# A change to a kernel

A Trainium2 kernel in raw Bass. Each change is traced through the code before it is run; then its result is given, and at the end why.

## The inputs

From the reference program:

~~~python
kernel_name = 'mk_prb_d1_jaxref_r4_1847a7'
~~~

The reference program's inputs, by name, type and shape:

~~~text
L0_attn_x: float32 [8, 512, 512]
L0_attn_time_decay: float32 [512]
L0_attn_time_first: float32 [512]
L0_attn_tm_k: float32 [512]
L0_attn_tm_v: float32 [512]
L0_attn_tm_r: float32 [512]
L0_attn_tm_g: float32 [512]
L0_attn_Wr: float32 [512, 512]
L0_attn_Wk: float32 [512, 512]
L0_attn_Wv: float32 [512, 512]
L0_attn_Wg: float32 [512, 512]
L0_attn_Wo: float32 [512, 512]
L0_attn_ln_g: float32 [512]
L0_attn_ln_b: float32 [512]
L0_ffn_w_norm: float32 [512]
L0_ffn_w_router: float32 [512, 32]
L0_ffn_w_gate: float32 [32, 512, 352]
L0_ffn_w_up: float32 [32, 512, 352]
L0_ffn_w_down: float32 [32, 352, 512]
L0_ffn_sw_gate: float32 [512, 1408]
L0_ffn_sw_up: float32 [512, 1408]
L0_ffn_sw_down: float32 [1408, 512]
L0_ffn_w_shared_gate: float32 [512, 1]
~~~

## The kernel

This version passes the check below. Parts that the changes do not touch are left out, as marked.

~~~python
from contextlib import ExitStack
import concourse.bass as bass
import numpy as np
from concourse import mybir
F32 = mybir.dt.float32
F32R = mybir.dt.float32r
BF16 = mybir.dt.bfloat16
U32 = mybir.dt.uint32
ALU = mybir.AluOpType
ACT = mybir.ActivationFunctionType
AX = mybir.AxisListType
P = 128
B, T, C = 8, 512, 512
KC = C // P
NT = T // P
E, TOPK, CAP = 32, 4, 256
# ... lines 17 to 26 left out
K_, V_, R_, G_, O_ = range(5)
# ... lines 28 to 36 left out
class Steps:
# ... lines 38 to 41 left out
    def step(self, ins):
        ins.then_inc(self.sem, 1)
# ... lines 44 to 49 left out
    def link(self, ins):
        self.step(ins)
        self.join()
    def end(self):
        assert self.n == self.per, (self.n, self.per)
def attention_stage(nc, keep, d):
    with ExitStack() as ctx:
# ... lines 57 to 75 left out
        token_id = const[:, 2 * P + E:2 * P + E + NT]
        before = sb("before", [P, P], BF16)
# ... lines 78 to 82 left out
        xnT = sb("xnT", [P, 2, KC, T + 1])
        xx = sb("xx", [P, KC, T])
        zT = sb("zT", [P, 2, 2, KC, P], F32R)
        mixf = sb("mixf", [P, 2, T])
        mix = sb("mix", [P, KC, 2, T], F32R)
        ek = sb("ek", [P, KC, T])
        ekv = sb("ekv", [P, KC, T])
        sr = sb("sr", [P, KC, T])
        a_sum = sb("a_sum", [P, T + 1])
        b_sum = sb("b_sum", [P, T + 1])
        den = sb("den", [P, T])
        evac = sb("evac", [P, 4, T])
        att = sb("att", [P, 2, 2, T], F32R)
# ... lines 96 to 108 left out
        chosen = sb("chosen", [P, NT, E], BF16)
        seen = sb("seen", [P, NT + 1, E], BF16)
# ... lines 111 to 128 left out
        w_loaded = [sem(f"w_loaded{i}") for i in range(5)]
        w_hi, w_lo = sem("w_hi"), sem("w_lo")
# ... lines 131 to 135 left out
        xn_turned, z_turned = sem("xn_turned"), sem("z_turned")
        xnT_made, zh_made, zl_made = sem("xnT_made"), sem("zh_made"), sem("zl_made")
        z_stored = [sem(f"z_stored{i}") for i in range(2)]
        zT_stored = [sem(f"zT_stored{i}") for i in range(2)]
        o_stored = [sem(f"o_stored{i}") for i in range(2)]
        scores_made, sh_made, rexp_made = sem("scores_made"), sem("sh_made"), sem("rexp_made")
        route_step, slot_made, rec_made = sem("route_step"), sem("slot_made"), sem("rec_made")
        lg_low = sem("lg_low")
        lg_made, chosen_made, pos_made, pos_read = sem("lg_made"), sem("chosen_made"), sem("pos_made"), sem("pos_read")
        scattered = sem("scattered")
        xx_made, mix_made, hi_made, lo_made, mix_used = (sem("xx_made"), sem("mix_made"), sem("hi_made"),
                                                         sem("lo_made"), sem("mix_used"))
        k_done, v_done, r_done, g_done, o_done = (sem(f"{n}_done") for n in "kvrgo")
        proj_done = [k_done, v_done, r_done, g_done, o_done]
        scales_kept = sem("scales_kept")
# ... lines 151 to 158 stand in the diff
            with eng.Fori(0, B // 2 - 1) as h:
                one_round(h * 2 + 1, 1, True, True)
                one_round(h * 2 + 2, 0, True, True)
            one_round(B - 1, 1, False, True)
        @block.sync
        def _(sp):
            def load_x(b, j):
                wait(sp, xn_made, b * NT + j + 1 - NT)
                sp.dma_start(x_in[:, j, :], d["x_tile"](b, j)).then_inc(x_loaded[j], 16)
            def store_z(b, j):
                sp.wait_ge(z_made, b * NT + j + 1)
                sp.dma_start(d["z_tile"](b, j), z[:, j % 2, :]).then_inc(z_stored[j % 2], 16)
            def store_zT(b, j):
                sp.wait_ge(zl_made, b * NT + j + 1)
                sp.dma_start(d["zT_tile"](b, j), zT[:, j % 2].bitcast(F32)).then_inc(zT_stored[j % 2], 16)
            def store_o(b, j):
                sp.wait_ge(o_made, b * NT + j + 1)
                sp.dma_start(d["o_tile"](b, j), evac[:, j, :]).then_inc(o_stored[j % 2], 16)
            sp.dma_start(const[:], d["const"]).then_inc(c_loaded, 16)
            for i, name in enumerate(("tm_k", "tm_v", "tm_r", "tm_g")):
                sp.dma_start(tm[:, i, :], d[name].rearrange("(p k) -> p k", k=KC)).then_inc(c_loaded, 16)
            with nc.allow_non_contiguous_dma(reason="512 values once"):
                for i, name in enumerate(("time_decay", "time_first")):
                    sp.dma_start(u_in[:, i, :], d[name].rearrange("(m p) -> p m", p=P)).then_inc(c_loaded, 16)
                sp.dma_start(wr_in[:, :, E:E + 1],
                             d["w_shared_gate"].rearrange("(p k) n -> p k n", k=KC)).then_inc(c_loaded, 16)
            sp.dma_start(wr_in[:, :, 0:E], d["w_router"].rearrange("(p k) n -> p k n", k=KC)).then_inc(c_loaded, 16)
            sp.dma_start(norm_w[:], d["w_norm"].rearrange("(o c) -> o c", o=1).to_broadcast([P, C])).then_inc(c_loaded, 16)
# ... lines 187 to 193 stand in the diff
            for pair in ((0, 1), (2, 3)):
                for j in pair:
# ... lines 196 to 205 stand in the diff
                        load_x(b + 1, j)
                    for j in (0, 1):
                        store_z(b + 1, j)
                    for j in (0, 1):
                        store_zT(b + 1, j)
                    for j in (2, 3):
                        store_z(b + 1, j)
# ... lines 213 to 218 stand in the diff
            rounds(sp, one_round)
            for j in range(NT):
                store_o(B - 1, j)
            for i in range(2):
                sp.wait_ge(z_stored[i], 16 * B * NT // 2)
                sp.wait_ge(zT_stored[i], 16 * B * NT // 2)
                sp.wait_ge(o_stored[i], 16 * B * NT // 2)
        @block.gpsimd
        def _(pool):
            pows = Steps(pool, pow_step, POWS)
            def norm_scales(b):
                wait(pool, scales_kept, b)
                wait(pool, z_made, b * NT)
                wait_apart(pool, (setup_pool, 6), stats_step, (b + 1) * STATS)
                mean, var = mv[:, :, 0], mv[:, :, 1]
                rstd, shift = scales[:, 0:NT], scales[:, NT:2 * NT]
                pows.round(b)
                pows.link(pool.tensor_scalar(var_eps[:], var, EPS, None, ALU.add))
                pows.link(pool.tensor_tensor(rstd, var_eps[:], mhalf[:], ALU.pow))
                pows.step(pool.tensor_tensor(shift, mean, rstd, ALU.mult))
                pows.step(pool.tensor_tensor(var_eps[:], rstd, rstd, ALU.mult))
                pows.join_apart((setup_pool, 6))
                pows.step(pool.tensor_scalar(shift, shift, -1.0, None, ALU.mult))
                pows.step(pool.tensor_tensor(var_eps[:], var_eps[:], var, ALU.mult))
                pows.join_apart((setup_pool, 6))
                pows.link(pool.tensor_scalar(var_eps[:], var_eps[:], EPS_RMS, None, ALU.add))
                pows.step(pool.tensor_tensor(r2[:], var_eps[:], mhalf[:], ALU.pow))
                pows.end()
            def shift_difference(b, half, k):
                if k == 0:
                    pool.wait_ge(xnT_made, (b + 1) * NT)
                wait(pool, mix_made, b * 16 - 3 + k)
                pool.tensor_tensor(xx[:, k, :], xnT[:, half, k, 0:T], xnT[:, half, k, 1:T + 1],
                                   ALU.subtract).then_inc(xx_made, 1)
            def mix_lo(b, i, k):
                n = b * 16 + i * 4 + k
                pool.wait_ge(hi_made, n + 1)
                pool.tensor_tensor(mix[:, k, 1, :], mixf[:, k % 2, :], mix[:, k, 0, :].bitcast(F32),
                                   ALU.subtract).then_inc(lo_made, 1)
            def scatter(b, first, last):
                if first == 0:
                    wait_apart(pool, (setup_pool, 6), slot_made, b + 1)
                for at in range(first, last):
                    pool.indirect_dma_start(
# ... lines 263 to 268 stand in the diff
                                   ALU.subtract).then_inc(al_made, 1)
            pool.memset(zero_tab[:], 0).then_inc(setup_pool, 1)
            pool.memset(mhalf[:], -0.5).then_inc(setup_pool, 1)
            pool.memset(ones[:], 1.0).then_inc(setup_pool, 1)
            pool.memset(seen[:], 0.0).then_inc(setup_pool, 1)
            pool.memset(a_sum[:, 0:1], 0.0).then_inc(setup_pool, 1)
            pool.memset(b_sum[:, 0:1], 0.0).then_inc(setup_pool, 1)
            pool.wait_ge(setup_pool, 6)
            norm_scales(0)
            for k in range(KC):
                shift_difference(0, 0, k)
            for k in range(KC):
                mix_lo(0, K_, k)
            pool.wait_ge(table_zeroed, 16)
            def one_round(b, half, more, before):
                mix_lo(b, V_, 0)
                mix_lo(b, V_, 1)
                if more:
                    norm_scales(b + 1)
                mix_lo(b, V_, 2)
                mix_lo(b, V_, 3)
                if before:
                    att_lo(b - 1, 0)
                    att_lo(b - 1, 1)
                for k in range(KC):
                    mix_lo(b, R_, k)
                scatter(b, 0, 2)
                if before:
                    att_lo(b - 1, 2)
                    att_lo(b - 1, 3)
                scatter(b, 2, 8)
                mix_lo(b, G_, 0)
                scatter(b, 8, 10)
                mix_lo(b, G_, 1)
                scatter(b, 10, 11)
                mix_lo(b, G_, 2)
                if more:
                    for k in range(KC - 1):
                        shift_difference(b + 1, 1 - half, k)
                mix_lo(b, G_, 3)
                if more:
                    mix_lo(b + 1, K_, 0)
                    shift_difference(b + 1, 1 - half, KC - 1)
                for k in range(1, KC):
# ... lines 313 to 318 stand in the diff
            pool.wait_ge(scattered, 16 * B * NT * TOPK)
        @block.scalar
        def _(act):
            def make_xn(b, j):
                n = b * NT + j
                if j == 0:
                    act.wait_ge(pow_step, (b + 1) * POWS)
                act.wait_ge(x_loaded[j], (b + 1) * 16)
                wait(act, xn_turned, n - 1)
                wait(act, z_made, n - 1)
                act.activation(xn[:, j % 2, :], x_in[:, j, :], ACT.Identity, bias=scales[:, NT + j:NT + j + 1],
                               scale=scales[:, j:j + 1]).then_inc(xn_made, 1)
            def keep_turned(b, half, j):
                n = b * NT + j
                act.wait_ge(xn_turned, n + 1)
                turned = ta[:].rearrange("p (k t) -> p k t", k=KC)
                if j == 0:
                    act.activation(xnT[:, half, :, 0:1], turned[:, :, 1:2], ACT.Copy)
                act.activation(xnT[:, half, :, 1 + j * P:1 + (j + 1) * P], turned, ACT.Copy).then_inc(xnT_made, 1)
                act.wait_ge(z_turned, n + 1)
                wait(act, scores_made, n - 1)
                wait(act, zl_made, n - 1)
                wait(act, zT_stored[j % 2], (b * 2 + j // 2) * 16)
                act.activation(zT[:, j % 2, 0], tz[j % 2][:].rearrange("p (k t) -> p k t", k=KC),
                               ACT.Copy).then_inc(zh_made, 1)
# ... lines 344 to 351 left out
            def exp_k(b, m):
                act.wait_ge(k_done, b * 4 + m + 1)
                wait(act, wkv_step, b * WKV - (WKV - 6 * m - 4))
                act.activation(ek[:, m, :], pj[m][:], ACT.Exp).then_inc(ek_made, 1)
            def gate_r(b, m):
                act.wait_ge(r_done, b * 4 + m + 1)
                wait(act, al_made, b * 4)
                act.activation(sr[:, m, :], pj[m][:], ACT.Sigmoid).then_inc(sr_made, 1)
            def gate_g(b, m):
                act.wait_ge(g_done, b * 4 + m + 1)
                wait(act, o_stored[m % 2], b * 32)
                act.activation(evac[:, m, :], pj[m][:], ACT.Sigmoid).then_inc(sg_made, 1)
            def route_exp(b):
                act.wait_ge(sh_made, b + 1)
                wait(act, rec_made, b)
                act.activation(ex[:], sh[:], ACT.Exp).then_inc(rexp_made, 1)
            def att_hi(b, m):
                act.wait_ge(att_made, b * 4 + m + 1)
                if m >= 2:
                    act.wait_ge(att_used, b * 3 + m - 1)
                act.activation(att[:, m % 2, 0, :], sr[:, m, :], ACT.Copy).then_inc(ah_made, 1)
            def keep_o(b, j):
                act.wait_ge(o_done, b * 4 + j + 1)
                act.wait_ge(gate_made, (b + 1) * 4)
                act.activation(evac[:, j, :], pj[j][:], ACT.Copy).then_inc(o_made, 1)
            act.wait_ge(c_loaded, 16 * 10)
            act.activation(u_mid[:], u_in[:, 0, :], ACT.Exp).then_inc(setup_act, 1)
            act.activation(first[:], u_in[:, 1, :], ACT.Exp).then_inc(setup_act, 1)
            act.wait_ge(setup_act, 2)
# ... lines 381 to 404 stand in the diff
                if before:
                    att_hi(b - 1, 0)
# ... lines 407 to 412 stand in the diff
                    att_hi(b - 1, 2)
                if more:
                    keep_turned(b + 1, 1 - half, 1)
                    make_xn(b + 1, 2)
                    make_xn(b + 1, 3)
                if before:
                    att_hi(b - 1, 3)
                    for j in range(NT):
                        keep_o(b - 1, j)
                if more:
                    keep_turned(b + 1, 1 - half, 2)
                    keep_turned(b + 1, 1 - half, 3)
                for k in range(KC - 1):
                    mix_hi(b, G_, k)
# ... lines 427 to 435 stand in the diff
                    mix_hi(b + 1, K_, 2)
                    mix_hi(b + 1, K_, 3)
            rounds(act, one_round)
            for m in range(4):
                att_hi(B - 1, m)
            for j in range(NT):
                keep_o(B - 1, j)
        @block.vector
        def _(dve):
            stats = Steps(dve, stats_step, STATS)
            route = Steps(dve, route_step, ROUTES)
            wkv = Steps(dve, wkv_step, WKV)
            def norm_stats(b):
                stats.round(b)
                wait(dve, pow_step, b * POWS)
# ... lines 451 to 457 left out
            def make_z(b, j):
                n = b * NT + j
                dve.wait_ge(xn_made, n + 1)
                wait(dve, z_turned, n - 1)
                wait(dve, z_stored[j % 2], (b * 2 + j // 2) * 16)
                dve.scalar_tensor_tensor(z[:, j % 2, :], xn[:, j % 2, :], r2[:, j:j + 1], norm_w[:],
                                         ALU.mult, ALU.mult).then_inc(z_made, 1)
# ... lines 465 to 469 left out
            def make_mix(b, half, i, k):
# ... lines 471 to 474 left out
                dve.scalar_tensor_tensor(mixf[:, k % 2, :], xx[:, k, :], tm[:, i, k:k + 1],
                                         xnT[:, half, k, 1:T + 1], ALU.mult, ALU.add).then_inc(mix_made, 1)
            def make_ekv(b, m):
# ... lines 478 to 480 left out
                dve.tensor_tensor(ekv[:, m, :], ek[:, m, :], pj[m][:], ALU.mult).then_inc(ekv_made, 1)
            def wkv_sums(b, m):
                wkv.round(b, m * 6)
                if m == 0:
                    dve.wait_ge(ekv_made, (b + 1) * 4)
                wkv.step(dve.tensor_tensor_scan(b_sum[:, 1:T + 1], decay[:, m:m + 1].to_broadcast([P, T]), ek[:, m, :],
                                                0.0, ALU.mult, ALU.add))
                wkv.step(dve.tensor_tensor_scan(a_sum[:, 1:T + 1], decay[:, m:m + 1].to_broadcast([P, T]), ekv[:, m, :],
                                                0.0, ALU.mult, ALU.add))
                wkv.join()
                wkv.step(dve.scalar_tensor_tensor(den[:], ek[:, m, :], first[:, m:m + 1], b_sum[:, 0:T],
                                                  ALU.mult, ALU.add))
                wkv.step(dve.scalar_tensor_tensor(ekv[:, m, :], ekv[:, m, :], first[:, m:m + 1], a_sum[:, 0:T],
                                                  ALU.mult, ALU.add))
            def wkv_quotient(b, m):
                wkv.round(b, m * 6 + 4)
# ... lines 497 to 506 stand in the diff
                    dve.wait_ge(wkv_step, (b + 1) * WKV)
                dve.tensor_tensor(sr[:, m, :], ekv[:, m, :], sr[:, m, :], ALU.mult).then_inc(att_made, 1)
            def choose(b):
                route.round(b, 0)
                dve.wait_ge(scores_made, (b + 1) * NT)
                parts = rp_lg.rearrange("p (j q e) -> p j q e", j=NT, q=2)
                dve.tensor_copy(lg[:], parts[:, :, 1, :]).then_inc(lg_low, 1)
                dve.wait_ge(lg_low, b + 1)
                dve.tensor_tensor(lg[:], lg[:], parts[:, :, 0, :], ALU.add).then_inc(lg_made, 1)
                wait_apart(dve, (setup_pool, 6), lg_made, b + 1)
                for j in range(NT):
                    route.step(dve.max(v8[:, j, :], lg[:, j, 0:E]))
                route.join_apart((setup_pool, 6))
                for j in range(NT):
                    route.step(dve.max_index(i8[:, j, :], v8[:, j, :], lg[:, j, 0:E]))
                wait(dve, rexp_made, b)
                dve.tensor_scalar(sh[:, :, E + TOPK], lg[:, :, E], -1.0, None, ALU.mult)
                dve.tensor_tensor(sh[:, :, 0:E], lg[:, :, 0:E], v8[:, :, 0:1].to_broadcast([P, NT, E]), ALU.subtract)
                dve.tensor_tensor(sh[:, :, E:E + TOPK], v8[:, :, 0:TOPK], v8[:, :, 0:1].to_broadcast([P, NT, TOPK]),
                                  ALU.subtract).then_inc(sh_made, 1)
                route.join()
                route.link(dve.tensor_copy(idxf[:].rearrange("p (j k) -> p j k", j=NT), i8[:, :, 0:TOPK]))
                route.link(dve.tensor_tensor(oh[:], idxf[:].unsqueeze(2).to_broadcast([P, NT * TOPK, E]),
                                             expert_id.unsqueeze(1).to_broadcast([P, NT * TOPK, E]), ALU.is_equal))
# ... lines 531 to 540 stand in the diff
                route.round(b, CHOOSE)
                dve.wait_ge(pos_made, b + 1)
                oh4 = oh[:].rearrange("p (j k) e -> p j k e", j=NT)
                pos4 = rp_pos.rearrange("p (j e) -> p j e", j=NT).unsqueeze(2).to_broadcast([P, NT, TOPK, E])
                dve.tensor_tensor(oh4, oh4, pos4, ALU.mult).then_inc(pos_read, 1)
                dve.wait_ge(pos_read, b + 1)
                route.link(dve.tensor_reduce(pos[:], oh[:], AX.X, ALU.add))
                dve.tensor_scalar(valid[:], pos[:], float(CAP), None, ALU.is_lt)
                dve.tensor_scalar(bad[:], pos[:], float(CAP), float(DROPPED), ALU.is_ge, ALU.mult)
                route.link(dve.tensor_scalar(second[:], pos[:], float(P), float(1 - P * ROW), ALU.is_ge, ALU.mult))
                dve.scalar_tensor_tensor(s1[:], idxf[:], float(NCT), bad[:], ALU.mult, ALU.add)
                route.link(dve.scalar_tensor_tensor(s2[:], pos[:], float(ROW), second[:], ALU.mult, ALU.add))
                wait(dve, scattered, b * NT * TOPK * 16)
                dve.tensor_copy(token[:], token_id)
                dve.tensor_tensor(slot[:], s1[:], s2[:], ALU.add).then_inc(slot_made, 1)
                dve.wait_ge(rexp_made, b + 1)
                dve.tensor_scalar(tot[:, :, 1], ex[:, :, E + TOPK], 1.0, None, ALU.add)
                route.link(dve.tensor_reduce(tot[:, :, 0], ex[:, :, 0:E], AX.X, ALU.add))
                route.link(dve.reciprocal(rtot[:], tot[:]))
                weight = rec[:, 0:NT * TOPK]
                route.link(dve.tensor_tensor(weight.rearrange("p (j k) -> p j k", j=NT), ex[:, :, E:E + TOPK],
                                             rtot[:, :, 0:1].to_broadcast([P, NT, TOPK]), ALU.mult))
                dve.tensor_copy(rec[:, NT * TOPK:], rtot[:, :, 1])
                route.link(dve.tensor_tensor(weight, weight, valid[:], ALU.mult))
                dve.wait_ge(slot_made, b + 1)
                dve.tensor_copy(keep["slot"][:, bass.ds(b * NT * TOPK, NT * TOPK)], slot[:])
                dve.tensor_copy(keep["rec"][:, bass.ds(b * REC + 2 * NT, REC - 2 * NT)], rec[:]).then_inc(rec_made, 1)
                route.end()
            dve.wait_ge(c_loaded, 16 * 10)
            dve.tensor_copy(before[:], before_in).then_inc(setup_dve, 1)
            dve.memset(wr_in[:, :, RW - 1:RW], 0.0).then_inc(setup_dve, 1)
            dve.wait_ge(setup_act, 4)
            dve.tensor_tensor(wr[:, :, 1, :], wr_in[:], wr[:, :, 0, :].bitcast(F32), ALU.subtract).then_inc(setup_dve, 1)
            dve.wait_ge(setup_pool, 6)
            def weight_lo(i):
# ... lines 576 to 590 stand in the diff
                if more:
                    norm_stats(b + 1)
                if before:
# ... lines 594 to 601 stand in the diff
                    make_z(b + 1, 1)
                make_mix(b, half, R_, 1)
                make_mix(b, half, R_, 2)
                for m in range(4):
                    make_ekv(b, m)
                make_mix(b, half, R_, 3)
# ... lines 608 to 613 stand in the diff
                    make_z(b + 1, 2)
                    make_z(b + 1, 3)
                make_mix(b, half, G_, 0)
                wkv_sums(b, 1)
                make_mix(b, half, G_, 1)
                wkv_quotient(b, 1)
                if more:
                    z_lo(b + 1, 2)
                    z_lo(b + 1, 3)
                wkv_sums(b, 2)
# ... lines 624 to 629 stand in the diff
                    make_mix(b + 1, 1 - half, K_, 0)
                wkv_sums(b, 3)
                if more:
                    make_mix(b + 1, 1 - half, K_, 1)
                wkv_quotient(b, 3)
# ... lines 635 to 642 stand in the diff
        @block.tensor
        def _(pe):
            def turn(b, j, src, dst, made, free, done, back):
                n = b * NT + j
                pe.wait_ge(made, n + 1)
                wait(pe, free, n - back)
                for k in range(KC):
                    last = pe.transpose(dst[:, k * P:(k + 1) * P],
                                        src[:, j % 2, :].rearrange("p (c k) -> p k c", k=KC)[:, k, :], ident)
                last.then_inc(done, 1)
            def turn_z(b, j):
                turn(b, j, z, tz[j % 2], z_made, zl_made, z_turned, 1)
            def turn_xn(b, j):
                turn(b, j, xn, ta, xn_made, xnT_made, xn_turned, 0)
            def score(b, j):
# ... lines 658 to 667 left out
            def count(b):
                pe.wait_ge(chosen_made, b + 1)
                wait(pe, pos_read, b)
                pe.matmul(rp_pos, before[:], chosen[:].rearrange("p j e -> p (j e)"), start=True, stop=False)
                pe.matmul(rp_pos, ones[:], seen[:, 0:NT, :].rearrange("p j e -> p (j e)"),
                          start=False, stop=True).then_inc(pos_made, 1)
            def taken(b, i, m):
                if i == K_:
                    wait(pe, sg_made, b * 4 - 3 + m if not isinstance(b, int) or b else 0)
                elif i == R_:
# ... lines 678 to 681 left out
                else:
                    pe.wait_ge(ek_made if i == V_ else sr_made, b * 4 + m + 1)
            def project(b, i):
                if isinstance(b, int) and b == 0:
                    pe.wait_ge(w_lo, i + 1)
                for k in range(KC):
                    n = b * 16 + i * 4 + k
                    pe.wait_ge(lo_made, n + 1)
                    for m in range(4):
                        if k == 0:
                            taken(b, i, m)
                        for q, (w_part, x_part) in enumerate(PRODUCTS):
                            last = pe.matmul(pj[m][:], w[i][:, w_part, k, m * P:(m + 1) * P], mix[:, k, x_part, :],
                                             start=(k == 0 and q == 0), stop=(k == KC - 1 and q == 2))
                        if k == KC - 1:
                            last.then_inc(proj_done[i], 1)
                    if k < KC - 1:
                        last.then_inc(mix_used, 1)
            def project_out(b, m, bank_taken):
                pe.wait_ge(al_made, b * 4 + m + 1)
                for j in range(NT):
                    if m == 0:
                        bank_taken(j)
                    for q, (x_part, w_part) in enumerate(PRODUCTS):
                        last = pe.matmul(pj[j][:], att[:, m % 2, x_part, j * P:(j + 1) * P], w[O_][:, w_part, m, :],
                                         start=(m == 0 and q == 0), stop=(m == 3 and q == 2))
                    if m == 3:
                        last.then_inc(o_done, 1)
                if m < 3:
                    last.then_inc(att_used, 1)
            pe.wait_ge(setup_dve, 3)
            for j in range(NT):
                turn_z(0, j)
                turn_xn(0, j)
                if j:
                    score(0, j - 1)
# ... lines 718 to 726 stand in the diff
                    turn_z(b + 1, 1)
                for m in range(4):
                    if before:
                        project_out(b - 1, m, lambda j: pe.wait_ge(ekv_made, b * 4 + j + 1))
                    if more and m == 0:
                        turn_xn(b + 1, 1)
                if more:
                    for j in (0, 1):
                        score(b + 1, j)
                        turn_z(b + 1, j + 2)
                        turn_xn(b + 1, j + 2)
                project(b, R_)
                if more:
                    score(b + 1, 2)
                    score(b + 1, 3)
                project(b, G_)
                if more:
                    count(b + 1)
                if not before:
                    pe.wait_ge(w_lo, 5)
            rounds(pe, one_round)
            for m in range(4):
                project_out(B - 1, m, lambda j: pe.wait_ge(sg_made, (B - 1) * 4 + j + 1))
def expert_stage(nc, keep, d):
    with ExitStack() as ctx:
# ... lines 752 to 775 left out
        gathered = [sem(f"e_gathered{i}") for i in range(2)]
# ... lines 777 to 794 left out
        @block.sync
        def _(sp):
            def load(e, half):
                wait(sp, wg_lo, e - 1)
                sp.dma_start(g_in[:, half, :], d["w_gate"](e)).then_inc(g_loaded[half], 16)
                wait(sp, wu_lo, e - 1)
                sp.dma_start(u_in[:, half, :], d["w_up"](e)).then_inc(u_loaded[half], 16)
                wait(sp, wd_lo, e - 1)
                sp.dma_start(d_in[:, half, 0:NF - 1, :], d["w_down_a"](e)).then_inc(d_loaded[half], 16)
                sp.dma_start(d_in[0:FT[-1][1], half, NF - 1, :], d["w_down_b"](e)).then_inc(d_loaded[half], 16)
            def one_expert(e, half, more, uses):
                if more == 2:
                    load(e + 2, half)
                sp.wait_ge(y_made, (e + 1) * NCT)
                sp.dma_start(d["y_rows"](e), y[:, half].rearrange("p c n -> p (c n)")).then_inc(y_stored[half], 16)
# ... lines 810 to 815 stand in the diff
                sp.wait_ge(y_stored[i], 16 * E // 2)
        @block.gpsimd
        def _(pool):
            def gather(e, half):
                wait(pool, turned, e - 1)
                wait_apart(pool, (table_loaded, 16), index_made, e + 1)
                for c in range(NCT):
                    pool.indirect_dma_start(
                        rows[:, half, c, :], None, d["z_rows"],
                        bass.IndirectOffsetOnAxis(ap=index[:, half, c, :], axis=0),
                    ).then_inc(gathered[half], 16)
            def gate_lo(e, half):
                pool.wait_ge(wg_hi, e + 1)
                pool.tensor_tensor(wg[:, half, 1, :], g_in[:, half, :], wg[:, half, 0, :].bitcast(F32),
# ... lines 830 to 897 left out
        def _(dve):
            def make_index(e, half, uses):
                wait(dve, gathered[half], (uses - 1) * 32)
# ... lines 901 to 917 left out
            def hidden(e, f):
                m = FT[f][1]
                dve.wait_ge(silu_made, e * NF + f + 1)
                dve.tensor_tensor(act_g[0:m, f, :], act_g[0:m, f, :], gu[f][0:m, 1, :], ALU.mult).then_inc(h_made, 1)
# ... lines 922 to 949 left out
        def _(pe):
            def turn(e, half, uses):
                pe.wait_ge(gathered[half], uses * 32)
# ... lines 953 to 996 left out
def output_stage(nc, keep, d):
    with ExitStack() as ctx:
# ... lines 999 to 1008 left out
        act_g = sb("s_act_g", [P, 2, T])
        h = sb("s_h", [P, 2, 2, T], F32R)
# ... lines 1011 to 1024 left out
        gp = [ctx.enter_context(nc.psum_tensor(f"s_gp{i}", [P, T], F32)) for i in range(2)]
        up = [ctx.enter_context(nc.psum_tensor(f"s_up{i}", [P, T], F32)) for i in range(2)]
# ... lines 1027 to 1029 left out
        w_hi, w_lo = sem("s_w_hi"), sem("s_w_lo")
# ... lines 1031 to 1036 left out
        gathered = [sem(f"s_gathered{k}") for k in range(TOPK)]
# ... lines 1038 to 1051 left out
        def _(sp):
# ... lines 1053 to 1065 left out
            def load_piece(f):
                wait(sp, w_lo, f - 1)
# ... lines 1068 to 1079 left out
            def one_round(b, half, more, r):
# ... lines 1081 to 1091 left out
                if first:
                    sp.wait_ge(w_lo, NFS)
# ... lines 1094 to 1102 left out
        def _(pool):
            base = Steps(pool, base_step, 2)
            rstd = Steps(pool, rstd_step, 2)
            def gather(b, j):
# ... lines 1107 to 1109 left out
                for k in range(TOPK):
# ... lines 1111 to 1115 left out
                    ).then_inc(gathered[k], 16)
            def add_base(b, j):
# ... lines 1118 to 1121 left out
                base.link(pool.tensor_tensor(total[:, j, :], xn[:], x[:], ALU.add))
                base.step(pool.tensor_tensor(total[:, j, :], total[:, j, :], ln_b[:], ALU.add))
            def attention_rstd(b, j):
# ... lines 1125 to 1128 left out
                rstd.link(pool.tensor_scalar(o_var[:], mv[:, 1:2], EPS, None, ALU.add))
# ... lines 1130 to 1146 left out
        def _(act):
# ... lines 1148 to 1162 left out
            def make_xn(b, j):
                n = b * NT + j
                if j == 0:
                    act.wait_ge(rec_made, b + 1)
                act.wait_ge(x_loaded, (n + 1) * 16)
                wait(act, base_step, n * 2)
                act.activation(xn[:], x[:], ACT.Identity, bias=rec[:, NT + j:NT + j + 1],
                               scale=rec[:, j:j + 1]).then_inc(xn_made, 1)
# ... lines 1171 to 1179 left out
            def one_round(b, half, more, r):
                for f in range(NFS):
# ... lines 1182 to 1188 left out
                    if f % 2 == 0 and f < 2 * NT:
                        make_xn(b, f // 2)
            rounds(act, one_round)
        @block.vector
        def _(dve):
            stats = Steps(dve, stats_step, 2)
            sums = Steps(dve, sum_step, 2)
            def hidden(b, half, f):
# ... lines 1197 to 1200 left out
                dve.tensor_tensor(act_g[:, i, :], act_g[:, i, :], up[i][:], ALU.mult).then_inc(h_made, 1)
# ... lines 1202 to 1207 left out
            def fetch_rec(b):
                wait(dve, total_made, b * NT)
                dve.tensor_copy(rec[:], keep["rec"][:, bass.ds(b * REC, REC)]).then_inc(rec_made, 1)
                for k in range(TOPK):
                    wait(dve, gathered[k], b * NT * 16)
# ... lines 1213 to 1221 left out
            def add_attention(b, j):
# ... lines 1223 to 1225 left out
                sums.link(dve.scalar_tensor_tensor(o[:], o[:], mv[:, 0:1], ln_g[:], ALU.subtract, ALU.mult))
                dve.wait_ge(rstd_step, (n + 1) * 2)
                dve.wait_ge(base_step, (n + 1) * 2)
                sums.link(dve.scalar_tensor_tensor(total[:, j, :], o[:], o_rstd[:, 0:1], total[:, j, :],
                                                   ALU.mult, ALU.add))
            def add_expert(b, j, k):
                n = b * NT + j
                dve.wait_ge(gathered[k], (n + 1) * 16)
# ... lines 1234 to 1236 left out
                dve.scalar_tensor_tensor(total[:, j, :], picked[:, k, :], rec[:, at:at + 1], total[:, j, :],
                                         ALU.mult, ALU.add).then_inc(picked_used, 1)
            def finish(b, j):
                dve.wait_ge(y_done, b * NT + j + 1)
                dve.wait_ge(picked_used, (b * NT + j + 1) * TOPK)
                dve.scalar_tensor_tensor(total[:, j, :], yp[j][:], rec[:, REC - NT + j:REC - NT + j + 1], total[:, j, :],
                                         ALU.mult, ALU.add).then_inc(total_made, 1)
            dve.wait_ge(setup, 1)
            fetch_rec(0)
            def piece_lo(f):
# ... lines 1247 to 1252 left out
                dve.tensor_tensor(wd[:, 1, f, :], piece[i][:, 2, :], wd[:, 0, f, :].bitcast(F32),
                                  ALU.subtract).then_inc(w_lo, 1)
# ... lines 1255 to 1284 left out
        def _(pe):
            def up_gate(b, half, f, r):
# ... lines 1287 to 1290 left out
                if isinstance(b, int) and b == 0:
                    pe.wait_ge(w_lo, f + 1)
# ... lines 1293 to 1322 left out
def rwkv_moe_kernel(nc, a, out):
    tokens = B * T
# ... lines 1325 to 1359 left out
def constants():
    r = np.arange(P, dtype=np.float32)
    token = np.arange(NT, dtype=np.float32)[None, :] * P + r[:, None] - T
    return np.concatenate([np.eye(P, dtype=np.float32), (r[:, None] < r[None, :]).astype(np.float32),
                           np.broadcast_to(np.arange(E, dtype=np.float32), (P, E)), token], axis=1)
def kernel(**inputs):
# ... lines 1366 to 1375 left out
    for name in ("Wr", "Wk", "Wv", "Wg", "Wo"):
        give(name, np.asarray(inputs["L0_attn_" + name]).T)
# ... lines 1378 to 1380 left out
    out = nc.dram_tensor("out", [B, T, C], F32, kind="ExternalOutput").ap()
# ... lines 1382 to 1384 left out
~~~

## The check

Each version is built for the chip and then run in the instruction-level simulator with its race detector on. The run must end, and the outputs must be finite and agree with the reference within bounds. A version can fail by a data race, a semaphore race, a deadlock, NaN or inf, wrong values, a read of memory that it has not written, or a refusal by the build. The simulator fills memory that was never written with NaN and refuses most reads of bytes that still belong to an earlier tile.

## Change 1, to the kernel above

~~~diff
--- before.py
+++ after.py
@@ -151,8 +151,8 @@
         ek_made, ekv_made, sr_made, sg_made = sem("ek_made"), sem("ekv_made"), sem("sr_made"), sem("sg_made")
         wkv_step, gate_made, att_made = sem("wkv_step"), sem("gate_made"), sem("att_made")
         ah_made, al_made, att_used, o_made = sem("ah_made"), sem("al_made"), sem("att_used"), sem("o_made")
-        stage = [ek[:], ekv[:], sr[:], ek[:], ekv[:]]
-        STATS, POWS, ROUTES, CHOOSE, WKV = 8, 8, 23, 16, 24
+        stage = [ek[:], ekv[:], sr[:], evac[:], evac[:]]
+        STATS, POWS, ROUTES, CHOOSE, WKV = 8, 8, 22, 15, 24
         block = ctx.enter_context(nc.Block())
         def rounds(eng, one_round):
             one_round(0, 0, True, False)
@@ -187,7 +187,7 @@
             for j in range(NT):
                 load_x(0, j)
             names = ("Wk", "Wv", "Wr", "Wg", "Wo")
-            for i in (K_, V_, R_):
+            for i in (K_, V_, R_, G_):
                 sp.dma_start(stage[i], d[names[i]].rearrange("(p k) n -> p k n", k=KC)).then_inc(w_loaded[i], 16)
             sp.wait_ge(setup_pool, 1)
             sp.dma_start(d["table"], zero_tab[:]).then_inc(table_zeroed, 16)
@@ -196,10 +196,6 @@
                     store_z(0, j)
                 for j in pair:
                     store_zT(0, j)
-            sp.wait_ge(w_lo, 1)
-            sp.dma_start(stage[G_], d["Wg"].rearrange("(p k) n -> p k n", k=KC)).then_inc(w_loaded[G_], 16)
-            sp.wait_ge(w_lo, 2)
-            sp.dma_start(stage[O_], d["Wo"].rearrange("(m p) n -> p m n", p=P)).then_inc(w_loaded[O_], 16)
             def one_round(b, half, more, before):
                 if more:
                     for j in range(NT):
@@ -213,6 +209,9 @@
                 if before:
                     for j in range(NT):
                         store_o(b - 1, j)
+                else:
+                    sp.wait_ge(w_lo, 4)
+                    sp.dma_start(stage[O_], d["Wo"].rearrange("(m p) n -> p m n", p=P)).then_inc(w_loaded[O_], 16)
                 if more:
                     for j in (2, 3):
                         store_zT(b + 1, j)
@@ -263,6 +262,10 @@
                         d["slots"], bass.IndirectOffsetOnAxis(ap=slot[:, at:at + 1], axis=0),
                         token[:, at // TOPK:at // TOPK + 1], None, bounds_check=SLOTS - 1, oob_is_err=False,
                     ).then_inc(scattered, 16)
+            def make_gate(b, m):
+                pool.wait_ge(sr_made, b * 4 + m + 1)
+                pool.wait_ge(sg_made, b * 4 + m + 1)
+                pool.tensor_tensor(sr[:, m, :], sr[:, m, :], evac[:, m, :], ALU.mult).then_inc(gate_made, 1)
             def att_lo(b, m):
                 pool.wait_ge(ah_made, b * 4 + m + 1)
                 pool.tensor_tensor(att[:, m % 2, 1, :], sr[:, m, :], att[:, m % 2, 0, :].bitcast(F32),
@@ -313,6 +316,8 @@
                     if more:
                         mix_lo(b + 1, K_, k)
                     scatter(b, 9 + 2 * k, min(11 + 2 * k, NT * TOPK))
+                for m in range(4):
+                    make_gate(b, m)
             rounds(pool, one_round)
             for m in range(4):
                 att_lo(B - 1, m)
@@ -381,24 +386,30 @@
             act.activation(decay[:], u_mid[:], ACT.Exp, scale=-1.0).then_inc(setup_act, 1)
             act.wait_ge(setup_dve, 2)
             act.activation(wr[:, :, 0, :], wr_in[:], ACT.Copy).then_inc(setup_act, 1)
-            for j in range(NT):
-                make_xn(0, j)
-                keep_turned(0, 0, j)
             def weight_hi(i):
                 act.wait_ge(w_loaded[i], 16)
                 act.activation(w[i][:, 0], stage[i], ACT.Copy).then_inc(w_hi, 1)
+            make_xn(0, 0)
+            make_xn(0, 1)
             weight_hi(K_)
+            for j in range(NT):
+                keep_turned(0, 0, j)
+                if j + 2 < NT:
+                    make_xn(0, j + 2)
             for k in range(KC):
                 mix_hi(0, K_, k)
-            for i in (V_, R_, G_, O_):
-                weight_hi(i)
+            weight_hi(V_)
             def one_round(b, half, more, before):
-                route_exp(b)
+                if before:
+                    route_exp(b)
                 for k in range(KC - 1):
                     mix_hi(b, V_, k)
                 for m in range(4):
                     exp_k(b, m)
                 mix_hi(b, V_, 3)
+                if not before:
+                    weight_hi(R_)
+                    route_exp(b)
                 if more:
                     make_xn(b + 1, 0)
                     make_xn(b + 1, 1)
@@ -407,6 +418,8 @@
                     att_hi(b - 1, 1)
                 for k in range(KC):
                     mix_hi(b, R_, k)
+                if not before:
+                    weight_hi(G_)
                 if more:
                     keep_turned(b + 1, 1 - half, 0)
                 if before:
@@ -427,9 +440,13 @@
                 for m in range(4):
                     gate_r(b, m)
                 mix_hi(b, G_, 3)
+                if not before:
+                    weight_hi(O_)
                 if more:
                     mix_hi(b + 1, K_, 0)
                     mix_hi(b + 1, K_, 1)
+                if not before:
+                    act.wait_ge(w_lo, 5)
                 for m in range(4):
                     gate_g(b, m)
                 if more:
@@ -497,10 +514,6 @@
                 wkv.join()
                 wkv.link(dve.reciprocal(den[:], den[:]))
                 wkv.step(dve.tensor_tensor(ekv[:, m, :], ekv[:, m, :], den[:], ALU.mult))
-            def make_gate(b, m):
-                dve.wait_ge(sr_made, b * 4 + m + 1)
-                dve.wait_ge(sg_made, b * 4 + m + 1)
-                dve.tensor_tensor(sr[:, m, :], sr[:, m, :], evac[:, m, :], ALU.mult).then_inc(gate_made, 1)
             def make_att(b, m):
                 if m == 0:
                     dve.wait_ge(gate_made, (b + 1) * 4)
@@ -531,10 +544,14 @@
                 wait(dve, pos_made, b)
                 with nc.allow_low_precision(reason="0 or 1"):
                     route.step(dve.tensor_reduce(chosen[:], oh[:].rearrange("p (j k) e -> p j e k", j=NT), AX.X, ALU.add))
+                dve.tensor_scalar(token_id, token_id, float(T), None, ALU.add)
                 route.link(dve.tensor_copy(seen[:, 0, :], seen[:, NT, :]))
                 for j in range(NT):
-                    route.link(dve.tensor_tensor(seen[:, j + 1, :], seen[:, j, :], chosen[:, j, :], ALU.add))
-                dve.tensor_scalar(token_id, token_id, float(T), None, ALU.add).then_inc(chosen_made, 1)
+                    ins = dve.tensor_tensor(seen[:, j + 1, :], seen[:, j, :], chosen[:, j, :], ALU.add)
+                    if j < NT - 1:
+                        route.link(ins)
+                ins.then_inc(chosen_made, 1)
+                dve.wait_ge(chosen_made, b + 1)
                 dve.wait_ge(pow_step, (b + 1) * POWS)
                 dve.tensor_copy(keep["rec"][:, bass.ds(b * REC, 2 * NT)], scales[:]).then_inc(scales_kept, 1)
             def assign(b):
@@ -576,15 +593,16 @@
                 dve.wait_ge(w_hi, i + 1)
                 dve.tensor_tensor(w[i][:, 1], stage[i], w[i][:, 0].bitcast(F32), ALU.subtract).then_inc(w_lo, 1)
             norm_stats(0)
+            make_z(0, 0)
+            make_z(0, 1)
+            weight_lo(K_)
             for j in range(NT):
-                make_z(0, j)
                 z_lo(0, j)
-            weight_lo(K_)
+                if j + 2 < NT:
+                    make_z(0, j + 2)
             for k in range(KC):
                 make_mix(0, 0, K_, k)
-            for i in (V_, R_, G_, O_):
-                weight_lo(i)
-            choose(0)
+            weight_lo(V_)
             def one_round(b, half, more, before):
                 make_mix(b, half, V_, 0)
                 make_mix(b, half, V_, 1)
@@ -594,8 +612,12 @@
                     for m in range(4):
                         make_att(b - 1, m)
                 make_mix(b, half, V_, 2)
-                assign(b)
+                if before:
+                    assign(b)
                 make_mix(b, half, V_, 3)
+                if not before:
+                    weight_lo(R_)
+                    choose(b)
                 make_mix(b, half, R_, 0)
                 if more:
                     make_z(b + 1, 0)
@@ -608,6 +630,9 @@
                 if more:
                     z_lo(b + 1, 0)
                     z_lo(b + 1, 1)
+                if not before:
+                    weight_lo(G_)
+                    assign(b)
                 wkv_sums(b, 0)
                 wkv_quotient(b, 0)
                 if more:
@@ -624,6 +649,8 @@
                 make_mix(b, half, G_, 2)
                 wkv_quotient(b, 2)
                 make_mix(b, half, G_, 3)
+                if not before:
+                    weight_lo(O_)
                 if more:
                     choose(b + 1)
                 if more:
@@ -635,8 +662,6 @@
                 if more:
                     make_mix(b + 1, 1 - half, K_, 2)
                     make_mix(b + 1, 1 - half, K_, 3)
-                for m in range(4):
-                    make_gate(b, m)
             rounds(dve, one_round)
             for m in range(4):
                 make_att(B - 1, m)
@@ -718,9 +743,9 @@
             score(0, NT - 1)
             def one_round(b, half, more, before):
                 project(b, K_)
+                project(b, V_)
                 if not before:
                     count(b)
-                project(b, V_)
                 if more:
                     turn_z(b + 1, 0)
                     turn_xn(b + 1, 0)
@@ -810,6 +835,7 @@
             sp.dma_start(table[:], d["table"]).then_inc(table_loaded, 16)
             sp.dma_start(ident[:], d["const"][:, 0:P]).then_inc(ident_loaded, 16)
             load(0, 0)
+            sp.wait_ge(gathered[0], 32)
             load(1, 1)
             experts(sp, one_expert)
             for i in range(2):
~~~

### Trace

1. The diff, in order.
- `stage`: G and O move from `ek`/`ekv` to `evac`; ROUTES 23→22, CHOOSE 16→15.
- SP: Wg loads at the start; Wo loads in round 0 behind `w_lo` 4.
- Pool gains `make_gate` at its round end; DVE loses it.
- ACT: preamble reordered; `weight_hi` R, G, O go into round 0, `route_exp(0)` goes to a later place in it, and `act.wait_ge(w_lo, 5)` stands before `gate_g`.
- DVE: `weight_lo` R, G, O, `choose(0)` and `assign(0)` take later places in round 0; the token update and last `seen` add change in `choose`.
- PE: `count(0)` follows `project(0, V_)`. Expert stage: SP waits `gathered[0]` 32 between two loads.

2. Staging in `evac`. It is `[P, 4, T]`, the shape of `ek`, so both rearranges fit. Wg is written once and read by `weight_hi(G_)` and `weight_lo(G_)`. The latter makes `w_lo` 4, and SP waits for 4 before Wo. Can `gate_g(0)` overwrite Wo too early? `act.wait_ge(w_lo, 5)` comes first, and the fifth increment is `weight_lo(O_)`, behind `w_hi` 5 and the load. No `store_o` runs in round 0.

3. The other stages. `exp_k(0)` overwrites `ek` after `k_done`, and `project(0, K_)` waits `w_lo` 1. `make_ekv` overwrites `ekv` on DVE after `v_done`, and `project(0, V_)` waits `w_lo` 2. `gate_r` overwrites `sr` after `r_done`, behind `w_lo` 3. Each read is ordered before the overwrite.

4. Step counts. `choose` has 4 max, 4 max_index, idxf, oh, chosen, seen copy and 3 linked adds: 15. `assign` has reduce, second, s2, total, reciprocal and two weights: 7. The sum of 22 agrees. The fourth add increments `chosen_made`, on which DVE then waits. The token update is followed by linked DVE instructions; the Trainium skill describes VectorE's queue as strict FIFO, so their completion also covers it before `assign` copies `token_id`.

5. Preamble. ACT runs xn 0 and 1, `weight_hi(K_)`, then `keep_turned(0)`; DVE runs z 0 and 1, `weight_lo(K_)`, `z_lo(0)`, z 2. `keep_turned(0,0)` needs the PE turns of tile 0, whose z is made before `weight_lo`. `make_xn(0,2)` needs `z_made` 1 and `xn_turned` 1. `keep_turned(0,2)` needs `scores_made` 1 and `zl_made` 1, both obtainable: `score(0,0)` follows `turn_xn(0,1)`, which needs `xnT_made` 1. No cycle.

6. Does `norm_scales(1)` deadlock on `scales_kept` 1, now later? Pool does mix_lo V0 and V1 and then waits. DVE's V2 and V3 reuse the two `mixf` slots freed by V0 and V1. ACT passes `exp_k` because project K needs only K's lows, then does mix_hi V3 and `weight_hi(R_)`. DVE does `weight_lo(R_)` and `choose(0)`, whose four scores are from the preamble. `scales_kept` becomes 1 and Pool goes on to V2 and V3; project V finishes.

7. Middle of round 0. ACT's `route_exp(0)` gets `sh_made` 1 from `choose(0)`. PE does `count(0)` after V and then the round-1 turns. ACT does mix_hi R0–R3, `weight_hi(G_)`, `keep_turned(1,0)`. DVE does `make_ekv`, R3, `z_lo(1,0)`, `z_lo(1,1)`, `weight_lo(G_)`, `assign(0)`. `pos_made` 1 is already on PE's path and `rexp_made` 1 is past, so `assign(0)` can finish. `make_z(1,2)` follows, which PE's `turn_z(1,2)` needs. Pool's scatter takes `slot_made` 1.

8. End of round 0. DVE's G2 needs G0's low, which Pool reaches after scatter 2–8. After G3, ACT does `weight_hi(O_)`: SP has issued z(1,0..3) and zT(1,0..1), and `w_lo` 4 is true. DVE then does `weight_lo(O_)` and `choose(1)`; scores 8 come from PE after project R. ACT's mix_hi(1,K,0) waits for DVE past `choose(1)`, and nothing there needs ACT's later `gate_g`. The queues continue.

9. `make_gate` on Pool. Operands are fp32 SBUF, so the ban on GpSimd touching PSUM is not met. Removed DVE waits: `sr_made` and `sg_made`; Pool now has both. `make_att` waits `gate_made` (b+1)*4 before touching `sr`, and `keep_o` waits the same before overwriting `evac`. `gate_r(b)` still waits `al_made`. Pool's preceding mix_lo(b+1,K,2..3) needs ACT after `gate_g`, which needs `g_done` and older stores, not this gate. In the last round, Pool's four gates precede `att_lo(B-1)`. These uses are ordered.

10. PSUM. `tz` (2), `ta` (1) and `pj` (4) fill seven banks, and `rp_lg` and `rp_pos` are both views, so they probably share the eighth. In round 0 `z_lo(1,0)` now precedes `assign(0)`, whose `oh4` product reads `rp_pos`. Can `score(1,0)` write `rp_lg` meanwhile? Formerly `assign` preceded that low part. The Trainium skill's PSUM page states that two engines on one bank and quadrant collide even at different columns. The body of `score` is left out, so a wait on `pos_read` there cannot be seen. `count` shows `wait(pe, pos_read, b)` although `chosen_made` already implies it, which points to explicit waits here. Such a wait would not deadlock, since `assign(0)` needs no round-1 score. This stays open.

11. Expert wait. `gather(0,0)` issues NCT = 2 transfers of 16, giving 32. It needs the table, loaded by earlier SP instructions, and an index, not `load(1, 1)`. The next gather into half 0 comes after its index waited for 32, so no later increment can meet this wait early.

12. Weighing. Counts, staging and queue order all close. The riskiest new access is `score(1, 0)` beside `assign(0)`'s `rp_pos` read, with its guard unprinted. Among printed accesses it is Wo into `evac`, closed by `sp.wait_ge(w_lo, 4)` and `act.wait_ge(w_lo, 5)`. The printed lines establish no failure; the forecast is a pass, with a bank conflict as the main alternative.

Verdict before the run: it passes the check (chance of passing: 66 in 100).

### Result

The version passed the check.

## Why change 1 passed

A near version deadlocked:

~~~text
DeadlockException: Deadlock detected!
simulate(): machine quiescent with 34 timeline(s) still parked — deadlock:
  core 0 I-105: parked on SemWait { wait: SyncWait { sync_type: semaphore, id: 119, ant_name: Some("z_made"), wait_mode: sem_ge_imm, wait_value: Some(7), wait_reg: None }, receive_overhead_ns: 0 }
  core 0 I-1173: parked on SemWait { wait: SyncWait { sync_type: semaphore, id: 120, ant_name: Some("xn_turned"), wait_mode: sem_ge_imm, wait_value: Some(7), wait_reg: None }, receive_overhead_ns: 8 }
[cut]
~~~

From that version to this one:

~~~diff
--- before.py
+++ after.py
@@ -419,4 +419,6 @@
                 for k in range(KC):
                     mix_hi(b, R_, k)
+                if not before:
+                    weight_hi(G_)
                 if more:
                     keep_turned(b + 1, 1 - half, 0)
@@ -434,6 +436,4 @@
                     keep_turned(b + 1, 1 - half, 2)
                     keep_turned(b + 1, 1 - half, 3)
-                if not before:
-                    weight_hi(G_)
                 for k in range(KC - 1):
                     mix_hi(b, G_, k)
~~~

The fragile place is round 0, where the split of Wg was moved into the middle of work on the next round. DVE runs `weight_lo(G_)`, which does `dve.wait_ge(w_hi, i + 1)`, that is `w_hi` 4, before `make_z(b + 1, 2)`. So ACT must reach `weight_hi(G_)` without needing that z tile.

In the near version ACT ran it only after `keep_turned(b + 1, 1 - half, 2)` and `3`. For b + 1 = 1, j = 2, n is 6, and `act.wait_ge(xn_turned, n + 1)` asks for 7. PE issues `turn_z(b + 1, j + 2)` before `turn_xn(b + 1, j + 2)`, and the former asks for `z_made` 7, the increment of `make_z(1, 2)`. DVE stands before it, waiting for ACT. The cycle closes.

The message shows both values: I-1173 on `xn_turned` 7 is likely ACT; I-105 on `z_made` 7 is likely SP's `store_z(1, 2)`, which asks for the same value. The DVE wait is not in the part shown.

In the passing version `weight_hi(G_)` directly follows the four `mix_hi(b, R_, k)`, before any `keep_turned(1, j)`. Its only wait is `w_loaded[G_]`, met by SP's early load. The rule, taken from the code, is that each engine's stream blocks at its first unmet wait.

The trace in hindsight. The forecast was right. Step 7 decided it: it places ACT's "`weight_hi(G_)`, `keep_turned(1,0)`" in that order, and sets `make_z(1,2)` after `weight_lo(G_)`. It did not spell out that `keep_turned(1,2)` needs `xn_turned` 7, which is where the near version stopped. Step 12 named other places as riskiest.

Recounted: 15 + 7 = 22 route steps, 2 × 16 = 32 gather increments, `w_lo` 4 and 5.

Step 10 rested on the left-out body of `score`, and its shared bank is a guess. The pass shows that the checker met no conflict there; it does not show the guard, nor settle the chip. Step 4's cover of the token update by later instructions is an inference from FIFO order.

To carry over. When setup work is interleaved into a pipelined round, check for each moved pair of producer and consumer that the producer's engine reaches it without waiting on anything the consumer's engine issues after its own wait.
